# A change to a kernel

A Trainium2 kernel in raw Bass. Each change is traced through the code before it is run; then its result is given, and at the end why.

## The inputs

From the reference program:

~~~python
kernel_name = 'mk_gnn_preln_d1_gnn_r8_7dddfc'
_drawn_inputs = setup_inputs
def setup_inputs(seed: int=0):
    np.random.seed(seed)
    _w = jnp.asarray
    def _rec_inputs():
        import jax
        import jax.numpy as jnp
        _gk = jax.random.key(seed)
        x = -0.0003713 + 1 * jax.random.normal(jax.random.fold_in(_gk, 1), (6250, 256), jnp.float32)
        _s = jax.random.randint(jax.random.fold_in(_gk, 2), (50000,), 0, 6250, jnp.int32)
        _d = jax.random.randint(jax.random.fold_in(_gk, 3), (50000,), 0, 6250, jnp.int32)
        _loop = jnp.arange(6250, dtype=jnp.int32)
        src = jnp.concatenate([_s, _d, _loop])
        dst = jnp.concatenate([_d, _s, _loop])
        _o = jnp.argsort(dst, stable=True)
        src = src[_o]
        dst = dst[_o]
        return (x, src, dst)
    x, src, dst = _rec_inputs()
    def _L0_gnn_setup():
        import jax, jax.numpy as jnp
        import numpy as np
        N, E, D, K, L = (6250, 200000, 256, 4, 2)
        TAU = 1.0
        def _scatter_mean(src, row, num_segments):
            sums = jax.ops.segment_sum(src, row, num_segments=num_segments)
            cnt = jax.ops.segment_sum(jnp.ones((src.shape[0],), dtype=src.dtype), row, num_segments=num_segments)
            return sums / jnp.maximum(cnt, 1.0)[:, None]
        key = jax.random.key(seed)
        k1, k2, k3, k4, k5 = jax.random.split(key, 5)
        x = jax.random.normal(k1, (N, D), dtype=jnp.float32)
        edge_index = jax.random.randint(k2, (2, E), 0, N, dtype=jnp.int64)
        lim_w = float(np.sqrt(6.0 / (2 * D + D)))
        W = jax.random.uniform(k3, (L, K, 2 * D, D), minval=-lim_w, maxval=lim_w, dtype=jnp.float32)
        lim_e = float(np.sqrt(1.0 / D))
        envW = jax.random.uniform(k4, (L, D, K), minval=-lim_e, maxval=lim_e, dtype=jnp.float32)
        envb = jax.random.uniform(k5, (L, K), minval=-lim_e, maxval=lim_e, dtype=jnp.float32)
        return {'x': x, 'edge_index': edge_index, 'W': W, 'envW': envW, 'envb': envb}
    _L0_gnn_all = _L0_gnn_setup()
    _L0_gnn_in = {k: v for k, v in _L0_gnn_all.items() if k in ('W', 'envW', 'envb')}
    del _L0_gnn_all
    return {'x': x, 'src': src, 'dst': dst, 'L0_gnn_W': _L0_gnn_in['W'], 'L0_gnn_envW': _L0_gnn_in['envW'], 'L0_gnn_envb': _L0_gnn_in['envb']}
def setup_inputs(seed=0):
    import zlib
    import numpy as np
    out = dict(_drawn_inputs(seed))
    spreads = {}
    factors = {'L0_gnn_envb': 4.672}
    for name, (base, spread) in spreads.items():
        noise = np.random.default_rng([zlib.crc32(name.encode()), seed]).standard_normal(out[name].shape)
        drawn = base * np.exp(spread * noise) if base else spread * noise
        out[name] = jnp.asarray(drawn.astype(out[name].dtype))
    for name, factor in factors.items():
        out[name] = (out[name] * factor).astype(out[name].dtype)
    return out
~~~

## The kernel

This version passes the check below. Parts that the changes do not touch are left out, as marked.

~~~python
from contextlib import ExitStack
import concourse.bass as bass
from concourse import mybir
P = 128
ALU = mybir.AluOpType
ACT = mybir.ActivationFunctionType
AX = mybir.AxisListType
F32 = mybir.dt.float32
BF16 = mybir.dt.bfloat16
F16 = mybir.dt.float16
F32R = mybir.dt.float32r
I32 = mybir.dt.int32
I16 = mybir.dt.int16
U8 = mybir.dt.uint8
LN_EPS = 1e-5
NO_NODE = 1 << 20
FAR = 1 << 14
UT = 2
# ... lines 19 to 24 stand in the diff
HIGH_BITS = -(1 << 12)
STAGE = 4
def gnn_kernel(nc, x, src, dst, W, envW, envb, out):
    N, D = x.shape
    E = src.shape[0]
    L, K, D2, _ = W.shape
    DC = D // P
    CC = D2 // P
    NB = -(-N // P)
    TAIL = N - (NB - 1) * P
    R = (NB - 1) // (PER_ROUND + 1)
    SPARSE = R * PER_ROUND + 1
    DENSE = R
    R_ALL = (NB - 1) // PER_ROUND
    ORDER = PER_ROUND + 1
    assert SPARSE + DENSE == NB and L == 2 and TAIL < P and PER_ROUND == 3
    assert R_ALL * PER_ROUND + 1 == NB
    U = -(-E // (P * UT * RU)) * RU
# ... lines 43 to 46 left out
    CH = next(c for c in range(1, 99) if PAIRS % c == 0 and PAIRS // c <= P)
    PR = PAIRS // CH
    assert UT == 2 and RU % 2 == 0 and STREAM < (1 << LO_BITS) and NB * P < FAR < 1 << 15
    XG = -(-NB // LOAD)
    HALF = K * D // 2
    assert PAIRS <= HALF
    WPB = -(-P // WIN)
    WPAIRS = WPB // 2
    WINS = DENSE * WPB
    WC = next(c for c in range(1, 99) if DENSE % c == 0 and WINS // c <= P)
    WP = WINS // WC
    KEYS = NB * WIN
    assert WPB % 2 == 0 and sum(PAIRS_IN) == WPAIRS and len(PAIRS_IN) == PER_ROUND and 2 * KEYS <= 512
    assert WINS <= HALF and E >= P
    DIV = 1024 // WIN + 1
    assert all((b * DIV) >> 10 == b // WIN for b in range(P))
    ROW = 2 * D + 2
# ... lines 64 to 70 stand in the diff
    TT = RR + 1
    PN = TT + 1
    ctx = ExitStack()
    def sb(name, shape, dt=F32):
        return ctx.enter_context(nc.sbuf_tensor(name, shape, dt))
    def psum(name, shape):
        return ctx.enter_context(nc.psum_tensor(name, shape, F32))
    def sem(name):
        return ctx.enter_context(nc.semaphore(name))
    def take(eng, s, n=1):
        eng.wait_ge(s, n)
        eng.sem_inc(s, -n)
    with ctx:
        zp_dram = [nc.dram_tensor(f"zp{l}_dram", (NB * P, 2 * D), F32).ap() for l in range(L)]
        z1_dram = nc.dram_tensor("z1_dram", (NB * P, D), F32).ap()
        a_dram = nc.dram_tensor("a_dram", (DENSE, P, NB * P), U8).ap()
        src_dram = nc.dram_tensor("src_dram", (P, TILES), I32).ap()
# ... lines 88 to 129 left out
        s_x = [sem(f"x{g}_loaded") for g in range(XG)]
# ... lines 131 to 158 left out
        s_hst = [sem(f"h{g}_stored") for g in range(XG)]
# ... lines 160 to 168 left out
        s_keyfree = sem("keys_free")
        s_win = [sem(f"window_pair{p}_summed") for p in range(2)]
        s_wfree = [sem(f"window_pair{p}_free") for p in range(2)]
        s_evac = sem("window_pair_moved")
        s_ast = sem("counts_stored")
        s_ald = sem("counts_loaded")
# ... lines 175 to 200 left out
        s_zload = [sem(f"z1_parts{g}_loaded") for g in range(XG)]
# ... lines 202 to 210 left out
        with edge_ctx:
# ... lines 212 to 218 left out
            stats = ed("stats", [P, LOAD + 1, 6])
# ... lines 220 to 225 left out
            xs_two = ed("xs", [P, 2, LOAD, D])
# ... lines 227 to 230 left out
            win_edge = ed("win_edge", [P, DENSE, WPB])
# ... lines 232 to 253 left out
            assert 2 * NB <= D
            compared = ed("compared", [PR, CH, 2, WINS])
            spare = w_sb[:].rearrange("p c k o -> p (c k o)")
            high = spare[:, 0:LOAD * D].rearrange("p (t d) -> p t d", d=D)
            third = spare[:, LOAD * D:2 * LOAD * D].rearrange("p (t d) -> p t d", d=D)
            assert 2 * LOAD * D <= CC * K * D
# ... lines 260 to 270 left out
            def load_edges(eng, tile_i, array, first, signal):
                n = E - first
                full, rest = divmod(n, 2 * P)
                whole = min(full // PR, CH)
                eng.dma_start(tile_i[:, 0:whole, :], array[first:first + whole * PR * 2 * P].rearrange(
                    "(c p e) -> p c e", p=PR, e=2 * P)).then_inc(signal, 16)
                left = full - whole * PR
                if left:
                    a = first + whole * PR * 2 * P
                    eng.dma_start(tile_i[0:left, whole, :], array[a:a + left * 2 * P].rearrange(
                        "(p e) -> p e", e=2 * P)).then_inc(signal, 16)
                if rest:
                    a = first + full * 2 * P
                    eng.dma_start(tile_i[left:left + 1, whole, 0:rest], array[a:a + rest].rearrange(
                        "(o e) -> o e", o=1)).then_inc(signal, 16)
            def edge_dmas(first):
                full, rest = divmod(E - first, 2 * P)
                return 16 * (1 + (1 if full % PR else 0) + (1 if rest else 0))
            def xrange(g):
                return g * LOAD, min((g + 1) * LOAD, NB)
            def value(t):
                return rows_of(t // LOAD)[:, t % LOAD, :]
            with nc.Block() as block:
                @block.sync
                def _(sp):
# ... lines 296 to 316 left out
                    for g in range(XG):
                        a, b = xrange(g)
                        sp.wait_ge(s_low, g + 1)
                        if g + 3 < XG:
# ... lines 321 to 330 left out
                def _(pool):
                    last = CH - 1
                    nc.gpsimd.memset(src_i[:, last, :], 0).then_inc(s_pad, 1)
                    nc.gpsimd.memset(dst_i[:, last, :], NO_NODE).then_inc(s_pad, 1)
# ... lines 335 to 347 left out
                    nc.gpsimd.iota(win_edge[:], pattern=[[P, DENSE], [WIN, WPB]], base=SPARSE * P, channel_multiplier=0,
# ... lines 349 to 356 left out
                    nc.gpsimd.memset(nxt_i[:, last, :], NO_NODE + 1).then_inc(s_pad, 1)
# ... lines 358 to 371 left out
                    for g in range(EDGES_AT, XG):
                        low_part(g)
                    for g in range(XG):
                        pool.wait_ge(s_hst[g], 16)
                @block.vector
                def _(dve):
# ... lines 378 to 460 left out
                    def make_keys():
# ... lines 462 to 464 left out
                        assert 5 * WINS <= 2 * LOAD * D
# ... lines 466 to 482 left out
                    def make_plan():
# ... lines 484 to 509 left out
                        settle(nc.vector.tensor_scalar(plan[:, DM:DM + R_ALL + 2], round_no[:], float(DENSE - 1), None,
                                                       ALU.min))
                        settle(nc.vector.tensor_scalar(turns_f[:, 0:1], every, float(R_ALL - R), float(R), ALU.mult,
# ... lines 513 to 528 left out
                    for g in range(XG):
# ... lines 530 to 540 left out
                    take_high(XG - 1)
# ... lines 542 to 547 left out
                    dve.wait_ge(s_low, XG)
# ... lines 549 to 553 left out
                def _(act):
# ... lines 555 to 565 left out
                    for g in range(XG):
                        a, b = xrange(g)
                        act.wait_ge(s_norm, 2 * g + 2)
                        for t in range(a, b):
                            if t == b - 2 and g + 1 < XG:
# ... lines 571 to 575 left out
                    place_high(XG - 1)
# ... lines 577 to 626 left out
            return main_ctx.enter_context(nc.sbuf_tensor(name, shape, dt))
        STRAIGHT, PLACES = 9, 10
        EARLY = 8
        with main_ctx:
            ring = mb("ring", [P, RU, UT, ROW], F32R)
            onehot = mb("onehot", [P, PLACES, UT, P], F32R)
            counts_sb = mb("counts_sb", [P, NB, P], U8)
            win_lo = mb("win_lo", [P, 2 * max(PAIRS_IN), P], BF16)
            win_key = mb("win_key", [P, 2 * max(PAIRS_IN), KEYS], BF16)
            stage = mb("stage", [P, 2, STAGE, P], F32R)
            def rounds_of(eng):
                return eng.value_load(plan[0:1, RR:RR + 1], min_val=R, max_val=R_ALL)
            def turns_of(eng):
                units = eng.value_load(plan[0:1, TT:TT + 1], min_val=2 * RU, max_val=STREAM + RU - 1)
                return nc.s_assert_within(eng.snap(units // RU), 2, -(-STREAM // RU),
                                          skip_runtime_bounds_check_because="units + RU - 1 over RU")
            def sparse_block(eng, r, i):
# ... lines 644 to 652 stand in the diff
                return eng.value_load(plan[0:1, bass.ds(r + DM, 1)], min_val=0, max_val=DENSE - 1)
            def units_of(eng, blk):
                packed = eng.value_load(plan[0:1, bass.ds(blk + BP, 1)], min_val=1 << LO_BITS,
                                        max_val=(STREAM << LO_BITS) + STREAM)
                lo = nc.s_assert_within(eng.snap(packed % (1 << LO_BITS)), 0, STREAM - 1,
                                        skip_runtime_bounds_check_because="packed so")
                hi = nc.s_assert_within(eng.snap(packed >> LO_BITS), 1, STREAM,
                                        skip_runtime_bounds_check_because="packed so")
                return lo, hi
# ... lines 662 to 668 stand in the diff
                eng.dma_start(zp[:, a:b, 0:2 * D].bitcast(F32), zp_dram[1][a * P:b * P, :].rearrange(
                    "(t p) d -> p t d", p=P)).then_inc(s_zload[g], 16)
            with nc.Block() as block:
                @block.gpsimd
                def _(pool):
                    turns = turns_of(pool)
                    pool.wait_ge(s_srcst, 16)
                    nc.gpsimd.memset(ring[:, :, :, 2 * D:].bitcast(F32), 1.0).then_inc(s_ones, 1)
                    for l in range(L):
                        if l:
                            pool.wait_ge(s_z1[0], 1)
                        with pool.Fori(0, turns) as turn:
                            for k in range(RU):
                                if k % (RU // 2) == 0:
                                    take(pool, s_idx[l][k // (RU // 2)], 16)
                                take(pool, s_free[l])
                                for t in range(UT):
# ... lines 686 to 691 left out
                def _(sp):
                    for h in range(2):
                        sp.sem_inc(s_idx[0][h], 16)
# ... lines 695 to 697 left out
                    for l in range(L):
                        if l:
# ... lines 700 to 706 left out
                            for g in range(XG - 2):
                                reload_rows(sp, g)
                            sp.wait_ge(s_z1[1], 1)
                        with sp.Fori(0, turns) as turn:
                            after = sp.snap((turn + 1) % TURNS_ALL)
                            for k in range(RU):
                                sp.wait_ge(s_gath[l][k], turn * (16 * UT) + 16 * UT)
                                sp.sem_inc(s_landed[l], 1)
# ... lines 715 to 722 left out
                def _(dve):
# ... lines 724 to 728 left out
                    dve.sem_inc(s_mixfree[0], 1)
                    dve.sem_inc(s_mixfree[1], 1)
                    dve.sem_inc(s_lgfree, 1)
                    dve.sem_inc(s_keyfree, 2)
                    others_from = dve.alloc_register("others_from")
                    others_to = dve.alloc_register("others_to")
                    def compare(u, place, units=1):
                        first = dve.snap((u % U) * UT)
                        n = units * UT
                        return nc.vector.tensor_tensor(
                            onehot[:, place:place + units, :, :].rearrange("p u t n -> p (u t) n"),
                            nodes[:].unsqueeze(1).to_broadcast([P, n, P]),
                            dst_t[:, bass.ds(first, n)].unsqueeze(2).to_broadcast([P, n, P]),
# ... lines 742 to 749 left out
                    def compare_first(blk):
                        lo, hi = units_of(dve, blk)
                        n = dve.snap(hi - lo)
                        settle(nc.vector.tensor_scalar(nodes[:], node0[:], block_base[:, bass.ds(blk, 1)], None,
                                                       ALU.add))
                        compare(lo, 0).then_inc(s_ohset[0], 1)
                        with dve.If(n >= STRAIGHT):
                            compare(unit_no(lo + 1), 1, 2).then_inc(s_ohset[1], 1)
                        with dve.Else():
                            for i in range(1, 3):
                                with dve.If(n > i):
                                    compare(unit_no(lo + i), i)
                            dve.sem_inc(s_ohset[1], 1)
                    def compare_next(blk):
                        lo, hi = units_of(dve, blk)
                        n = dve.snap(hi - lo)
                        with dve.If(n >= STRAIGHT):
                            for i in range(3, STRAIGHT - 2, 2):
                                compare(unit_no(lo + i), i, 2).then_inc(s_ohset[(i + 1) // 2], 1)
                        with dve.Else():
                            for i in range(3, STRAIGHT - 1):
                                with dve.If(n > i):
                                    compare(unit_no(lo + i), i)
                            for i in range(3, STRAIGHT - 2, 2):
                                dve.sem_inc(s_ohset[(i + 1) // 2], 1)
                        with dve.If(n >= STRAIGHT):
                            with dve.If(n > STRAIGHT):
                                compare(unit_no(lo + STRAIGHT), STRAIGHT)
                            compare(unit_no(lo + STRAIGHT - 2), STRAIGHT - 2, 2).then_inc(s_ohset[4], 1)
                        with dve.Else():
                            compare(lo, 0).then_inc(s_ohset[4], 1)
                        dve.reg_mov(others_from, lo + PLACES)
                        dve.reg_mov(others_to, hi)
                    def window_keys(dn, g, i):
                        a, b = (0, 2) if i == 0 else (2, PAIRS_IN[g])
                        take(dve, s_keyfree)
                        w = nc.s_assert_within(dve.snap(dn * WPB + 2 * (PAIR_FROM[g] + a)), 0, WINS - 2 * (b - a),
                                               skip_runtime_bounds_check_because="windows of one block")
                        n = 2 * (b - a)
                        nc.vector.tensor_tensor(
                            win_lo[:, 2 * a:2 * b, :], lo16[:].unsqueeze(1).to_broadcast([P, n, P]),
                            lo_w[:, bass.ds(w, n)].unsqueeze(2).to_broadcast([P, n, P]), ALU.is_equal)
                        nc.vector.tensor_tensor(
                            win_key[:, 2 * a:2 * b, :], key16[:].unsqueeze(1).to_broadcast([P, n, KEYS]),
                            key_w[:, bass.ds(w, n)].unsqueeze(2).to_broadcast([P, n, KEYS]),
                            ALU.is_equal).then_inc(s_key[i], 1)
# ... lines 796 to 806 left out
                    def take_logits(l):
                        take(dve, s_logit)
                        settle(nc.vector.tensor_tensor(logits[:], lg_ps[:, 0:K], bias[:, l * K:(l + 1) * K], ALU.add))
                        dve.sem_inc(s_lgfree, 1)
# ... lines 811 to 815 left out
                    def combine_half(i):
# ... lines 817 to 828 left out
                        if i == 0:
                            dve.sem_inc(s_mixfree[0], 1)
                    def result():
                        take(dve, s_over)
                        dve.sem_inc(s_mixfree[1], 1)
                        take(dve, s_xin, 16)
                        take(dve, s_ofree)
                        nc.vector.scalar_tensor_tensor(out=z_out[:], in0=mix[:], scalar=0.0, in1=x_in,
                                                       op0=ALU.max, op1=ALU.add).then_inc(s_res, 1)
                    def split():
                        take(dve, s_hi)
                        settle(nc.vector.tensor_scalar(parts[:, 0:D].bitcast(I32), z_out[:].bitcast(I32), HIGH_BITS,
                                                       None, ALU.bitwise_and))
                        nc.vector.tensor_tensor(parts[:, D:2 * D], z_out[:], parts[:, 0:D],
                                                ALU.subtract).then_inc(s_lo, 1)
                    for l in range(L):
                        first = l == 0
# ... lines 846 to 856 stand in the diff
                            dn = dense_no(dve, r)
# ... lines 858 to 873 stand in the diff
                                    split()
                                if build:
# ... lines 876 to 885 stand in the diff
                                        compare_first(sparse_block(dve, more, 1))
                                combine_half(1)
                                if not first:
                                    result()
                            if first:
                                split()
                        take_logits(l)
                        take_weights()
                        combine_half(0)
                        combine_half(1)
                        if first:
                            split()
                        else:
                            result()
                @block.scalar
                def _(act):
                    rounds = rounds_of(act)
                    act.sem_inc(s_zfs, 16)
                    act.sem_inc(s_hls, 16)
                    act.sem_inc(s_out, 16)
                    for p in range(2):
                        act.sem_inc(s_wfree[p], 1)
                    act.sem_inc(s_sfree, 2)
                    def fill_stage(g):
                        take(act, s_sfree)
                        n = min(STAGE, NB - g * STAGE)
                        nc.scalar.activation(stage[:, g % 2, 0:n, :], counts_sb[:, g * STAGE:g * STAGE + n, :],
                                             ACT.Copy).then_inc(s_staged, 1)
                    def move_pair(g, j):
                        p = j % 2
                        take(act, s_win[p])
                        at = 2 * WIN * (PAIR_FROM[g] + j)
                        two = win_ps[p][:, 0:2 * KEYS].rearrange("p (v c n) -> p c v n", v=2, n=WIN)
                        if at + 2 * WIN <= P:
                            nc.scalar.activation(counts_sb[:, :, at:at + 2 * WIN].rearrange(
                                "p c (v n) -> p c v n", n=WIN), two, ACT.Copy).then_inc(s_evac, 1)
                        else:
                            nc.scalar.activation(counts_sb[:, :, at:at + WIN], two[:, :, 0, :],
                                                 ACT.Copy).then_inc(s_evac, 1)
                            nc.scalar.activation(counts_sb[:, :, at + WIN:P], two[:, :, 1, 0:P - at - WIN],
                                                 ACT.Copy).then_inc(s_evac, 1)
                            take(act, s_evac)
                        take(act, s_evac)
                        act.sem_inc(s_wfree[p], 1)
                    def store_counts(dn):
                        act.dma_start(a_dram[bass.ds(dn, 1), :, :].rearrange("o p e -> p (o e)"),
                                      counts_sb[:].rearrange("p c n -> p (c n)")).then_inc(s_ast, 16)
                    THIRD = -(-NB // 3)
                    def load_counts(dn, i):
                        a, b = i * THIRD, min((i + 1) * THIRD, NB)
                        act.dma_start(counts_sb[:, a:b, :].rearrange("p c n -> p (c n)"),
                                      a_dram[bass.ds(dn, 1), :, a * P:b * P].rearrange(
                                          "o p e -> p (o e)")).then_inc(s_ald, 16)
# ... lines 939 to 959 left out
                    def scale_z(l, par):
                        take(act, s_wts)
                        nc.scalar.activation(mix[:], z_in[:, par, :], ACT.Copy, scale=wts[:, K:K + 1]).then_inc(s_zs, 1)
                        if l == L - 1:
                            take(act, s_out, 16)
                            act.sem_inc(s_ofree, 1)
                    def begin(l):
                        if l < L - 1:
                            take(act, s_over)
                            act.sem_inc(s_mixfree[1], 1)
# ... lines 970 to 981 left out
                                whole = nc.s_assert_within(blk, 0, NB - 2,
                                                           skip_runtime_bounds_check_because="just compared")
                                act.dma_start(out[bass.ds(whole * P, P), :], z_out[:]).then_inc(s_out, 16)
                            with act.Else():
                                act.dma_start(out[(NB - 1) * P:N, :], z_out[0:TAIL, :]).then_inc(s_out, 16)
                    nc.scalar.activation(negmax[:], ones_col[:], ACT.Exp)
                    for l in range(L):
                        first = l == 0
                        if not first:
                            take(act, s_zfs, 16)
                            take(act, s_hls, 16)
                            act.sem_inc(s_z1[0], 1)
                            act.sem_inc(s_z1[1], 1)
                            fetch(sparse_block(act, act.snap(rounds * 0), 0), 0, "z")
                            for c in range(CC):
                                act.dma_start(w_sb[:, c, :, :], W[l, :, c * P:(c + 1) * P, :].rearrange(
# ... lines 998 to 1022 stand in the diff
                                copy_mean()
                                if dense:
                                    for g in range(4, 6):
                                        fill_stage(g)
                                if build and GROUP_AT[k] == 0:
                                    take(act, s_ast, 16)
                                exps()
                                if dense:
                                    for g in range(6, 8):
                                        fill_stage(g)
                                scale_z(l, k % 2)
                                if dense:
                                    for g in range(8, 10):
                                        fill_stage(g)
                                if first and k:
                                    finish(l, block_of(act, r, dn, k - 1))
                                if dense:
                                    for g in range(10, STAGES):
                                        fill_stage(g)
                                copy_z()
                                if build:
                                    for j in range(PAIRS_IN[GROUP_AT[k]]):
# ... lines 1045 to 1051 stand in the diff
                                        fill_stage(g)
                                begin(l)
                                if not first or k == ORDER - 1:
                                    finish(l, blk)
                                if first and k == 2:
                                    act.sem_inc(s_zkept, 1)
                        blk = sparse_block(act, rounds, 0)
                        if not first:
                            fetch(blk, 0, "x")
                        copy_mean()
                        exps()
                        scale_z(l, 0)
# ... lines 1064 to 1070 stand in the diff
                    def turn_z(l, par):
                        if l:
                            take(pe, s_zfetch[par], 16)
                        else:
                            take(pe, s_zin)
                        for c in range(DC):
                            mm = pe.transpose(turn_ps[:, 0, c, :], z_in[:, par, c * P:(c + 1) * P], ident[:])
                        mm.then_inc(s_turnz, 1)
                    def turn_mean():
                        take(pe, s_mean)
                        for c in range(DC):
                            mm = pe.transpose(turn_ps[:, 1, c, :], mean[:, c * P:(c + 1) * P], ident[:])
                        mm.then_inc(s_turnm, 1)
                    def header(blk):
                        lo, hi = units_of(pe, blk)
                        return {"lo": lo, "hi": hi, "n": pe.snap(hi - lo)}
                    def places(head):
                        head["at"] = [pe.snap((head["lo"] + i) % RU) for i in range(PLACES)]
                    def add(l, head, bank, place, at=None, frees="last"):
                        other = at is not None
# ... lines 1091 to 1094 left out
                        for t in range(UT):
# ... lines 1096 to 1099 left out
                            if frees == "last" and t == 0 and place:
# ... lines 1101 to 1115 left out
                        for i in range(1, STRAIGHT - 1):
                            with pe.If(head["n"] > i):
                                add(l, head, bank, i)
                    def more_units(l, head, bank):
                        with pe.If(head["n"] > STRAIGHT):
                            add(l, head, bank, STRAIGHT)
                            with pe.If(head["n"] > PLACES):
                                pe.matmul(agg_ps[:, bank, 2 * P + P:], ident[:], ident[:], start=False, stop=True,
                                          skip_group_check=True).then_inc(s_ohf, 1)
                                with pe.Fori(head["lo"] + PLACES, head["hi"]) as u:
                                    add(l, head, bank, PLACES - 1, pe.snap(unit_no(u) % RU))
                    def group_sum(l, g, bank):
                        take(pe, s_staged)
                        for i in range(min(STAGE, NB - g * STAGE)):
                            c = g * STAGE + i
                            pe.matmul(agg_ps[:, bank, 0:D + 2], stage[:, g % 2, i, :], zp[:, c, D:2 * D + 2],
                                      start=c == 0, stop=True, skip_group_check=True)
                            mm = pe.matmul(agg_ps[:, bank, 0:D], stage[:, g % 2, i, :], zp[:, c, 0:D],
                                           start=False, stop=True, skip_group_check=True)
                        mm.then_inc(s_sfree, 1)
                    def window_pair(j, last):
                        p = j % 2
                        take(pe, s_wfree[p])
                        if j == 0 or j == 2:
                            take(pe, s_key[j // 2])
                        for v in range(2):
                            mm = pe.matmul(win_ps[p][:, v * KEYS:(v + 1) * KEYS], win_lo[:, 2 * j + v, :],
                                           win_key[:, 2 * j + v, :], start=True, stop=True, skip_group_check=True)
                        mm.then_inc(s_win[p], 1)
                        if last:
                            pe.sem_inc(s_keyfree, 2)
                    def logits_of(l):
                        take(pe, s_Tz)
                        take(pe, s_lgfree)
                        for c in range(DC):
                            mm = pe.matmul(lg_ps[:, 0:K], turned_z[:, c, :], envw_sb[:, l, c, :], start=(c == 0),
                                           stop=(c == DC - 1))
                        mm.then_inc(s_logit, 1)
                        pe.wait_ge(s_w[l], 16 * CC)
                    PRODUCTS = [(0, 0, 0), (0, 0, 1), (1, 0, 0), (1, 0, 1), (0, 1, 0), (0, 1, 1), (1, 1, 0), (1, 1, 1)]
                    def product(q):
                        i, what, c = PRODUCTS[q]
                        if what == 0 and c == 0:
                            take(pe, s_mixfree[i])
                        w = w_sb[:, (1 - what) * DC + c, :, :].rearrange("p k o -> p (k o)")
                        mm = pe.matmul(mix_ps[i][:, :], (turned_z, turned_m)[what][:, c, :],
                                       w[:, i * HALF:(i + 1) * HALF], start=what == 0 and c == 0,
                                       stop=what == 1 and c == 1)
                        if what == 1 and c == 1:
                            mm.then_inc(s_half[i], 1)
                        return mm
                    def sparse_slot(l, r, k, dn, head):
                        bank, par = (k + 1) % 2, (k + 1) % 2
                        rest = head is not None
# ... lines 1170 to 1172 left out
                        if not rest:
                            head = header(block_of(pe, r, dn, k + 1))
# ... lines 1175 to 1193 left out
                                unit(l, head, bank, 4)
                                product(3)
                                unit(l, head, bank, 5)
                                unit(l, head, bank, 6)
                                take(pe, s_Tm)
                                product(4)
                                unit(l, head, bank, 7)
                                unit(l, head, bank, 8)
                                product(5)
                        with pe.Else():
                            few_units(l, head, bank)
                            product(2)
                            product(3)
                            take(pe, s_Tm)
                            product(4)
                            product(5)
                        more_units(l, head, bank)
                        turn_z(l, par)
                        pairs = PAIRS_IN[GROUP_AT[k]] if build else 0
                        for j in range(min(pairs, 2)):
                            window_pair(j, False)
                        product(6).then_inc(s_agg, 1)
                        for j in range(2, min(pairs, 4)):
                            window_pair(j, j == pairs - 1)
                        product(7)
# ... lines 1219 to 1225 stand in the diff
                            for g in range(XG):
                                pe.wait_ge(s_zload[g], 16)
                        product(0)
                        head = header(block_of(pe, r, dn, k + 2))
                        group_sum(l, 0, bank)
                        product(1)
                        places(head)
                        group_sum(l, 1, bank)
                        turn_mean()
                        product(2)
                        group_sum(l, 2, bank)
                        def units(a):
                            with pe.If(head["n"] >= STRAIGHT):
                                for i in range(a, a + 2):
                                    unit(l, head, 1 - bank, i)
                        units(0)
                        product(3)
# ... lines 1243 to 1248 left out
                        group_sum(l, 6, bank)
                        units(4)
                        product(5)
                        group_sum(l, 7, bank)
                        group_sum(l, 8, bank)
                        group_sum(l, 9, bank)
                        group_sum(l, 10, bank)
                        turn_z(l, par)
                        units(6)
                        for g in range(11, STAGES):
                            group_sum(l, g, bank)
                        product(6).then_inc(s_agg, 1)
                        product(7)
                        return head
                    pe.wait_ge(s_ones, 1)
                    for l in range(L):
                        first = l == 0
# ... lines 1266 to 1273 stand in the diff
                        take(pe, s_landed[l])
                        with pe.If(head["n"] >= STRAIGHT):
                            for i in range(STRAIGHT):
                                unit(l, head, 0, i)
                        with pe.Else():
                            few_units(l, head, 0)
# ... lines 1280 to 1291 stand in the diff
                        turn_mean()
                        product(2)
                        product(3)
                        take(pe, s_Tm)
                        for q in range(4, 8):
                            product(q)
_INS = ["x", "src", "dst", "L0_gnn_W", "L0_gnn_envW", "L0_gnn_envb"]
def kernel(**inputs):
    import numpy as np
    import concourse.bacc as bacc
    from concourse.bass_utils import run_bass_kernel_spmd
    nc = bacc.Bacc("TRN2", target_bir_lowering=False, num_devices=1)
    arrays, args = {}, []
    for name in _INS:
        a = np.ascontiguousarray(inputs[name])
        arrays[f"in_{name}"] = a
        args.append(nc.dram_tensor(f"in_{name}", a.shape, mybir.dt.from_np(a.dtype), kind="ExternalInput").ap())
# ... lines 1309 to 1312 left out
~~~

## The check

Each version is built for the chip and then run in the instruction-level simulator with its race detector on. The run must end, and the outputs must be finite and agree with the reference within bounds. A version can fail by a data race, a semaphore race, a deadlock, NaN or inf, wrong values, a read of memory that it has not written, or a refusal by the build. The simulator fills memory that was never written with NaN and refuses most reads of bytes that still belong to an earlier tile.

## Change 1, to the kernel above

~~~diff
--- before.py
+++ after.py
@@ -19,6 +19,7 @@
 RU = 12
 LOAD = 7
 PER_ROUND = 3
+DENSE_AT = 1
 WIN = 5
 PAIRS_IN = (5, 4, 4)
 LO_BITS = 15
@@ -64,7 +65,8 @@
     STAGES = -(-NB // STAGE)
     SLOTS = RU * UT
     assert STREAM << LO_BITS < 1 << 31
-    assert (XG - 2) * LOAD <= min((R - 1) * PER_ROUND + 2, NB - DENSE)
+    assert 1 <= DENSE_AT < PER_ROUND
+    assert (XG - 2) * LOAD <= min((R - 1) * PER_ROUND + DENSE_AT + 1, NB - DENSE)
     BP = 0
     DM = NB + 1
     RR = DM + R_ALL + 2
@@ -644,9 +646,9 @@
                 return nc.s_assert_within(eng.snap(r * PER_ROUND + i), 0, NB - 1,
                                           skip_runtime_bounds_check_because="rounds * blocks_per_round < NB")
             def block_of(eng, r, dn, k):
-                if k < PER_ROUND:
+                if k <= DENSE_AT:
                     return sparse_block(eng, r, k)
-                if k == PER_ROUND:
+                if k == DENSE_AT + 1:
                     return eng.snap(dn + SPARSE)
                 return sparse_block(eng, r, k - 1)
             def dense_no(eng, r):
@@ -662,7 +664,10 @@
             def unit_no(u):
                 return nc.s_assert_within(u, 0, STREAM - 1,
                                           skip_runtime_bounds_check_because="lo <= unit < hi <= stream")
-            GROUP_AT = {PER_ROUND: 0, 0: 1, 1: 2}
+            GROUP_AT = {(DENSE_AT + 1 + g) % ORDER: g for g in range(PER_ROUND)}
+            AHEAD = [g for g in range(PER_ROUND) if DENSE_AT + 1 + g < ORDER]
+            def build_at(k):
+                return GROUP_AT[k] if k in GROUP_AT else None
             PAIR_FROM = [sum(PAIRS_IN[:g]) for g in range(PER_ROUND + 1)]
             def reload_rows(eng, g):
                 a, b = xrange(g)
@@ -846,11 +851,15 @@
                         zero = dve.snap(rounds * 0)
                         if first:
                             keep_z(0, 0)
-                            window_keys(zero, 0, 0)
-                            window_keys(zero, 0, 1)
+                            window_keys(zero, AHEAD[0], 0)
+                            window_keys(zero, AHEAD[0], 1)
                         compare_first(sparse_block(dve, zero, 0))
                         compare_next(sparse_block(dve, zero, 0))
                         compare_rest()
+                        if first:
+                            for g in AHEAD[1:]:
+                                window_keys(zero, g, 0)
+                                window_keys(zero, g, 1)
                         take_mean(l, sparse_block(dve, zero, 0), 0)
                         compare_first(sparse_block(dve, zero, 1))
                         with dve.Fori(0, rounds) as r:
@@ -858,16 +867,16 @@
                             dn1 = dense_no(dve, r + 1)
                             for k in range(ORDER):
                                 build = first and k in GROUP_AT
-                                if k < PER_ROUND:
-                                    compare_next(sparse_block(dve, r, k + 1))
-                                if k != PER_ROUND - 1:
+                                if k != DENSE_AT + 1:
+                                    compare_next(sparse_block(dve, r, k + 1 if k <= DENSE_AT else k))
+                                if k != DENSE_AT:
                                     compare_rest()
                                 take_logits(l)
                                 if first:
                                     keep_z(block_of(dve, r, dn, k + 1), (k + 1) % 2)
                                 if build:
                                     g = GROUP_AT[k]
-                                    of = dn if g else dn1
+                                    of = dn1 if k > DENSE_AT else dn
                                     window_keys(of, g, 0)
                                 take_weights()
                                 if first and k:
@@ -876,10 +885,10 @@
                                     window_keys(of, g, 1)
                                 combine_half(0)
                                 take_mean(l, block_of(dve, r, dn, k + 1), (k + 1) % 2)
-                                if first and k == PER_ROUND - 1:
+                                if first and k == DENSE_AT:
                                     dve.sem_inc(s_zused, 1)
-                                if k < PER_ROUND - 1:
-                                    compare_first(sparse_block(dve, r, k + 2))
+                                if k < PER_ROUND and k != DENSE_AT:
+                                    compare_first(sparse_block(dve, r, k + 2 if k < DENSE_AT else k + 1))
                                 elif k == PER_ROUND:
                                     more = dve.snap(r + 1)
                                     with dve.If(more < rounds):
@@ -998,25 +1007,25 @@
                                     "k p o -> p k o")).then_inc(s_w[l], 16)
                             for g in range(XG - 2, XG):
                                 reload_rows(act, g)
-                            load_counts(0, 0)
+                            for i in AHEAD:
+                                load_counts(0, i)
                         copy_z()
                         if first:
-                            for j in range(PAIRS_IN[0]):
-                                move_pair(0, j)
+                            for g in AHEAD:
+                                for j in range(PAIRS_IN[g]):
+                                    move_pair(g, j)
                         with act.Fori(0, rounds) as r:
                             dn = dense_no(act, r)
                             dn1 = dense_no(act, r + 1)
                             for k in range(ORDER):
                                 blk = block_of(act, r, dn, k)
-                                dense = k == PER_ROUND - 1
+                                dense = k == DENSE_AT
                                 build = first and k in GROUP_AT
                                 if not first:
                                     fetch(block_of(act, r, dn, k + 1), (k + 1) % 2, "z")
                                     fetch(blk, 0, "x")
-                                    if k < 2:
-                                        load_counts(dn, k + 1)
-                                    elif not dense:
-                                        load_counts(dn1, 0)
+                                    if build_at(k) is not None:
+                                        load_counts(dn1 if k > DENSE_AT else dn, build_at(k))
                                 if dense:
                                     for g in range(2, 4):
                                         fill_stage(g)
@@ -1045,7 +1054,7 @@
                                         move_pair(GROUP_AT[k], j)
                                     if GROUP_AT[k] == PER_ROUND - 1:
                                         store_counts(dn)
-                                if k == PER_ROUND - 2:
+                                if k == DENSE_AT - 1:
                                     if not first:
                                         take(act, s_ald, 3 * 16)
                                     for g in range(2):
@@ -1064,7 +1073,7 @@
                         begin(l)
                         finish(l, blk)
                     act.wait_ge(s_out, 16)
-                    take(act, s_ald, 16)
+                    take(act, s_ald, len(AHEAD) * 16)
                 @block.tensor
                 def _(pe):
                     rounds = rounds_of(pe)
@@ -1219,7 +1228,7 @@
                         for j in range(4, pairs):
                             window_pair(j, j == pairs - 1)
                     def dense_slot(l, r, dn):
-                        k = PER_ROUND - 1
+                        k = DENSE_AT
                         bank, par = (k + 1) % 2, (k + 1) % 2
                         logits_of(l)
                         if l:
@@ -1266,8 +1275,8 @@
                         pe.sem_inc(s_free[l], RU)
                         turn_z(l, 0)
                         if first:
-                            for j in range(PAIRS_IN[0]):
-                                window_pair(j, j == PAIRS_IN[0] - 1)
+                            for j in range(PAIRS_IN[AHEAD[0]]):
+                                window_pair(j, j == PAIRS_IN[AHEAD[0]] - 1)
                         zero = pe.snap(rounds * 0)
                         head = header(sparse_block(pe, zero, 0))
                         places(head)
@@ -1280,12 +1289,18 @@
                         more_units(l, head, 0)
                         pe.matmul(agg_ps[:, 0, 2 * P + P:], ident[:], ident[:], start=False, stop=True,
                                   skip_group_check=True).then_inc(s_agg, 1)
+                        if first:
+                            for g in AHEAD[1:]:
+                                for j in range(PAIRS_IN[g]):
+                                    window_pair(j, j == PAIRS_IN[g] - 1)
                         with pe.Fori(0, rounds) as r:
                             dn = dense_no(pe, r)
-                            for k in range(PER_ROUND - 1):
+                            for k in range(DENSE_AT):
                                 sparse_slot(l, r, k, dn, None)
                             head = dense_slot(l, r, dn)
-                            sparse_slot(l, r, PER_ROUND, dn, head)
+                            sparse_slot(l, r, DENSE_AT + 1, dn, head)
+                            for k in range(DENSE_AT + 2, ORDER):
+                                sparse_slot(l, r, k, dn, None)
                         logits_of(l)
                         product(0)
                         product(1)
~~~

### Trace

1. Hunks in diff order.
- Adds `DENSE_AT = 1`.
- Asserts on `DENSE_AT` and on the reload bound.
- `block_of` puts the dense block at slot k = 2 of the order.
- `GROUP_AT` changes; `AHEAD` and `build_at` are new.
- DVE prologue: window keys of `AHEAD[0]`, then after `compare_rest()` those of `AHEAD[1:]` (`win_lo`, `win_key`, `s_keyfree`, `s_key`).
- DVE loop: compare schedule, `of`, `s_zused`.
- ACT: count preloads, prologue `move_pair`, `dense`, per-slot loads, early `fill_stage`, final `s_ald` take.
- PE: `dense_slot` k, prologue `window_pair` for two groups (`win_ps`, `s_win`, `s_wfree`), slot order.

2. Constants. N=6250 gives NB=49, R=12, SPARSE=37, DENSE=12, R_ALL=16, ORDER=4, XG=7. The reload assert reads 35 <= min(11*3+2, 37) = 35, which holds. `GROUP_AT` = {2:0, 3:1, 0:2} and `AHEAD` = [0, 1]. In the old layout the same formulas would give {3:0, 0:1, 1:2} and [0], which agrees with the removed line.

3. Are block and bank numbers consistent? Slots 0, 1, 2, 3 aggregate sparse 3r+1, the dense block, sparse 3r+2 and sparse 3r+3. `dense_slot` returns `block_of(.., k + 2)` = `block_of(3)` = sparse 3r+2, which slot 2 takes. The dense bank is (1+1)%2=0, its units go to `1 - bank`=1, and slot 2 uses (2+1)%2=1. Bank 1 was read by the mean of slot 0; `turn_mean()` stands before `units(0)`, so its `take(pe, s_mean)` comes after that read. Consistent.

4. Does DVE prepare the one-hots in that order? k=0: next and rest of 3r+1, then first of 3r+2. k=1: next of 3r+2, no rest, no first. k=2: rest of 3r+2, then first of 3r+3. k=3: next and rest of 3r+3, then first of the next round's block 1 if `more < rounds`. Each block gets first, next, rest exactly once, in PE's order. In the last round the final first is skipped. This closes.

5. Can `counts_sb` be overwritten too early in layer 0? Group 2 is moved at k=0, `store_counts(dn)` follows, stages 0 and 1 are filled, and the remaining fills come at k=1. At k=2 (`GROUP_AT`=0) ACT does `take(act, s_ast, 16)` before moving group 0 of dn1. One store and one take per round balance.

6. Layer 1 counts. The prologue loads thirds 0 and 1, and k=0 loads third 2, so `take(act, s_ald, 3 * 16)` sees exactly 48. Then k=2 and k=3 load thirds 0 and 1 of dn1. At the end two loads remain and `len(AHEAD) * 16` = 32 is taken. Thirds 0 and 1 are reloaded after the dense slot's fills, whose early stages have already passed the `s_sfree` handshake. Balanced.

7. Does the earlier reload of `zp` lose rows? `s_zkept` still rises at k=2, where blocks 33 and 34 have been passed to `finish`, so 35 rows blocks match the bound. Later `keep_z` reads touch sparse 35 and 36, outside groups 0 to 4. SP's own waits lie in left-out lines; nothing printed contradicts them.

8. Can the new prologue deadlock? DVE issues group 0's keys, using the initial `s_keyfree` of 2. PE runs five pairs, with ACT moving and freeing them, and adds 2 to `s_keyfree`. PE then runs the units of block 0 without needing new keys, signals `s_agg`, and does group 1, whose keys DVE issues before `take_mean`. ACT is already in its group 1 moves. No cycle appears.

9. Is PE really finished with `win_lo` and `win_key` when DVE writes group 1's keys there? The release is `pe.sem_inc(s_keyfree, 2)`, a separate instruction after `mm.then_inc(s_win[p], 1)`. The Trainium skill (PSUM page) says a standalone increment fires when earlier instructions have been dispatched, not completed, and that a completion signal must sit on the engine instruction or on a drain. The code is elsewhere written to that rule: `settle(...)` precedes `dve.sem_inc(s_lgfree, 1)`, `take(act, s_evac)` precedes `act.sem_inc(s_wfree[p], 1)`, and extra `ident` matmuls exist to carry `s_agg` and `s_ohf`.

10. What orders this release inside the loop? There `window_keys(of, g, 0)` follows `take_logits(l)`. `s_logit` sits on a PE matmul issued after all pairs of the earlier slot, and the tensor page says matmuls complete in program order. So in the loop a real completion covers the weak release, for both key halves.

11. What covers the prologue? Between group 0's keys and group 1's, DVE runs only `compare_first`, `compare_next` and `compare_rest` of block 0. The first two show no wait on PE. `compare_rest` is left out, but its range starts at `lo + PLACES`. Block 0 has about 128*17 = 2176 edges, so at 256 edges a unit about 9 units. PE signals `s_ohf` only with `n > PLACES` = 10, so no such handshake is expected.

12. Which bytes collide? Group 0 has five pairs, j=0..4. j=2 waited for ACT's move of j=0, j=3 for that of j=1, and j=4 for that of j=2. So pairs 0, 1 and 2 are known complete when PE reaches the increment; pairs 3 and 4 are not. `window_keys(zero, 1, 0)` writes indices 0:4 (pairs 0 and 1), which is safe through that chain. `window_keys(zero, 1, 1)` has a, b = 2, 4 and writes 4:8, which includes pair 3 (indices 6 and 7). PE's matmuls of j=3 read `win_lo[:, 6:8, :]` and `win_key[:, 6:8, :]`. Their own increment is on `s_win[1]`, to ACT, which passes it on to PE, and no signal that covers them is expected to reach DVE before this write. DVE takes its second unit of `s_keyfree` from the same single increment of 2, so nothing new is learned. The read and the write are unordered.

13. Is the group 1 data otherwise right? DVE signals `s_key[0]` and `s_key[1]`, and PE takes them at j=0 and j=2; the windows come from `PAIR_FROM[1]`=5. Values would be right if timing is kind; the fault is ordering, which a race detector reports regardless of timing.

14. Weighing. The schedule, banks, counts and semaphore totals all close. The open place is the prologue's reuse of the key buffers behind a standalone PE increment, which the loop never relies on alone. The remaining doubt is whether the simulator treats that increment as following matmul completion. The forecast is a data race on `win_lo`/`win_key` between PE's pair 3 and DVE's second half of group 1.

Verdict before the run: it fails with a data race (chance of passing: 36 in 100).

### Result

The version failed with a data race.

~~~text
RaceCondition: Single-core race (core 0)
WRITE(win_lo) without proper synchronization with prior op READ(win_lo) which is PE instruction #67, but this WRITE is only synchronized with PE instructions through #66.
Prior Instruction I-4909 :  PE Matmult out=[dt.float32@win1_ps_set:[[512, 128], [1, 245]]] in=[dt.bfloat16@win_key_set+1470:[[2450, 128], [1, 245]], dt.bfloat16@win_lo_set+768:[[1280, 128], [1, 128]]] start_tensor_calc=True stop_tensor_calc=True tile_size=(128, 128) tile_position=(0, 0) 
Current Instruction I-1428 : DVE TensorTensor out=[dt.bfloat16@win_lo_set+512:[[1280, 128], [1, 512]]] in=[dt.float16@lo16_set:[[128, 128], [0, 4], [1, 128]], dt.float16@lo_w_set+14:[[312, 128], [1, 4], [0, 128]]] op=AluOpType.is_equal 
~~~

## Trying a fix

Step 12 found it: the DVE write at `win_lo` +512, length 512, overlaps PE #67's read at +768, pair 3; DVE knows only #66. A completion is needed; `s_agg`, likely taken in `take_mean`, supplies it as `s_logit` does in the loop.

~~~diff
--- before.py
+++ after.py
@@ -857,9 +857,9 @@
                         compare_next(sparse_block(dve, zero, 0))
                         compare_rest()
+                        take_mean(l, sparse_block(dve, zero, 0), 0)
                         if first:
                             for g in AHEAD[1:]:
                                 window_keys(zero, g, 0)
                                 window_keys(zero, g, 1)
-                        take_mean(l, sparse_block(dve, zero, 0), 0)
                         compare_first(sparse_block(dve, zero, 1))
                         with dve.Fori(0, rounds) as r:
~~~

PE signals `s_agg` on a matmul after all of group 0's pairs and before group 1's, so keys written after `take_mean` follow every old read, and PE needs no new key before that signal. Every semaphore total stays as it was. The risks are that the left-out `take_mean` waits for ACT, which is inside group 1's moves, and that this early race hid a second fault in the reordered loop or the reload. Passing is likelier than not. Chance of passing: 77 in 100.

The patched version passed the check.

The run confirms that ordering group 1's keys behind `take_mean` closes the race; the patched version was not run on a chip. That `take_mean` takes `s_agg` was a guess at left-out lines. The pass shows that `take_mean` waits for a completion that covers pair 3's reads, and `s_agg` is the signal in the printed code that fits. The patch cures the fault but adds more order than needed: these keys now follow block 0's units too, and may no longer overlap them. The standalone `pe.sem_inc(s_keyfree, 2)` in `window_pair` stays, the other place to mend.

## Why change 1 failed

The rule is on the PSUM page of the Trainium skill: a semaphore operation on the sequencer follows the dispatch of earlier engine instructions, not their completion. Before the change the prologue built one key group, and the loop's next fill came after `take_logits`, whose signal sits on a later matmul. By that page a chip has the same unordered overwrite; whether its timing would hit was not run.

The trace in hindsight. The forecast was right. Step 12 decided it by naming the pair and the half of the keys that collide; steps 9 and 10 supplied the rule and what covered the loop. Step 11 rested on a left-out `compare_rest` and an estimate of about 9 units; step 7 rested on left-out SP waits. The failing run settles the doubt of step 14: the simulator does not count the standalone increment as completion. The patched version bears out step 13: with the order supplied, no wrong values appear. It ends without a deadlock too, but in the new order of DVE; step 8 reasoned about the order before the patch, which the failing run did not carry to its end.

To carry over. When a change repeats a buffer's fill outside the loop, check whether its release is a standalone increment on the reading engine's sequencer. If it is, and that engine has not first waited for the completion of its last read or drained, check that the writer also waits, before the new fill, for a completion that covers the last read: one on that read itself, or one on a later instruction that completes after it, as `s_logit` does inside the loop.
